# A change to a kernel

A Trainium2 kernel in raw Bass. Each change is traced through the code before it is run; then its result is given, and at the end why.

## The kernel

This version passes the check below. Parts that the changes do not touch are left out, as marked.

~~~python
import concourse.bass as bass
from concourse import mybir
from contextlib import ExitStack
P = 128
SG = 8
def network(nc, a, out, N, E):
    fp32, i32, bf16 = mybir.dt.float32, mybir.dt.int32, mybir.dt.bfloat16
    ALU, ACT = mybir.AluOpType, mybir.ActivationFunctionType
    AX = mybir.AxisListType.X
    PE_ = mybir.EngineType.PE
    SP_ = mybir.EngineType.SP
    D = a["x"].shape[1]
# ... lines 13 to 15 left out
    NR = a["L3_gnn_rule_ids"].shape[0]
    TE = -(-E // P)
    TN = -(-N // P)
    SLOTS = -(-(TE + TN - 1) // (2 * SG)) * 2 * SG
    G = SLOTS // SG
    SC = -(-SLOTS // P)
    NT = TN + 1
    assert NT % 2 == 0 and SLOTS - (TE + TN - 1) <= 1 and G % 2 == 0
    M = NT // 2
    C = NT * D
# ... lines 26 to 29 left out
    with ctx:
        def sb(name, shape, dt=fp32):
            return ctx.enter_context(nc.sbuf_tensor(name, shape, dt))
        def sem(name):
            return ctx.enter_context(nc.semaphore(name))
        def dram(name, shape, dt=fp32):
            return nc.dram_tensor(name, shape, dt, kind="Internal").ap()
        pack_d = dram("edge_pack", (TE, 4 * P), i32)
        dst_d = dram("dst_shifted", (TE + 1, P), i32)
        ea_d = dram("edge_attr_padded", (TE * P, ED))
        table0_d = dram("table0", (NT * P, R0 * D))
# ... lines 41 to 46 stand in the diff
        def early(rows_, shape, dt=fp32):
            n = 1
            for k in shape:
                n *= k
            x = flat[0:rows_, taken[0]:taken[0] + n]
            taken[0] += n
            assert taken[0] <= SLOTS * D
            if dt != fp32:
                x = x.bitcast(dt)
            if len(shape) == 1:
                return x
            names = "abcd"[:len(shape)]
            return x.rearrange(f"p ({' '.join(names)}) -> p {' '.join(names)}", **dict(zip(names, shape)))
        ident = sb("ident", [P, P])
# ... lines 61 to 66 stand in the diff
        zero_i = early(1, [P], i32)
        w0 = early(P, [R0, D])
# ... lines 69 to 73 left out
        w1c = early(P, [4, D])
# ... lines 75 to 91 left out
        def row(name):
            return rows[:, ROWS.index(name), :].unsqueeze(1).broadcast_to([P, NT, D])
# ... lines 94 to 105 left out
        drel = sb("drel", [P, SLOTS])
        idx0 = early(P, [SLOTS], i32)
        idx1 = early(P, [SLOTS], i32)
        idx3 = sb("idx3", [P, SLOTS], i32)
        seg_start = sb("seg_start", [P, SC, P])
        seg_end = sb("seg_end", [P, SC, P])
# ... lines 112 to 134 stand in the diff
        msg = sb("msg", [P, 2, SG, D])
        stage = early(P, [4, R0 * D])
        base = sb("base", [P, SC * P])
        rule_e = sb("rule_e", [P, SC * P, NR])
        pack = early(P, [SC, 4, P], i32)
# ... lines 140 to 145 stand in the diff
        tp = [ps[:, 2048:2560], ps[:, 2560:3072]]
        eb = [ps[:, 3072:3584], ps[:, 3584:4096]]
        def rows_in(t, q):
            return t.rearrange("p a b -> p (a b)")[:, q * SC * P:(q + 1) * SC * P].rearrange("p (c k) -> p c k", c=SC)
        keep_s, keep_e, open_s, open_e, f1, f2, f3 = [rows_in(t[:, :, :], q) for t, q in ((u, 0), (u, 1), (u, 2), (v, 0), (v, 1), (v, 2), (hT, 0))]
        prob = oh[:, :, :, :].rearrange("p b s k -> p (b s k)").rearrange("p (r c k) -> p r c k", r=NR, c=SC)
# ... lines 152 to 158 stand in the diff
        carry_col = sb("carry_col", [P, SC, NR])
        def products(x, w=D):
            return x.rearrange("p (q y) -> p q y", q=2)[:, :, 0:M * w].rearrange("p q (m d) -> p q m d", d=w)
        def by_parity(t):
            return t.rearrange("p (m q) d -> p q m d", q=2)
        def row2(name):
            return rows[:, ROWS.index(name), :].unsqueeze(1).unsqueeze(1).broadcast_to([P, 2, M, D])
        def tiles(x):
            return x[:, 0:C].rearrange("p (t d) -> p t d", t=NT)
        S = {}
        def s(name):
            if name not in S:
                S[name] = sem(name)
# ... lines 172 to 181 stand in the diff
            n = [nc.snap(word & ((1 << NBITS) - 1), min_val=0, max_val=NT - 1)]
            for j in range(SG - 1):
                n.append(nc.snap(n[-1] + ((word >> (NBITS + j)) & 1), min_val=0, max_val=NT - 1))
            return n
        def tables(eng, l, half):
            for b in range(4):
                half(l, 0, b, l == 0)
            with eng.Fori(1, NT // 4) as it:
                for b in range(4):
# ... lines 191 to 206 stand in the diff
        WEIGHTS = []
        def weight(dst, src):
# ... lines 209 to 231 left out
        def _(sp):
# ... lines 233 to 247 left out
            for d, w in WEIGHTS:
                sp.dma_start(d, w).then_inc(s("weights"), 16)
            sp.dma_start(ea_d[0:E, :].rearrange("(p k) d -> p (k d)", p=16), a["edge_attr_32"].rearrange("(p k) d -> p (k d)", p=16)).then_inc(s("ea_scratch"), 16)
            sp.dma_start(ea_d[E:TE * P, :].rearrange("n d -> (n d)").unsqueeze(0), zeros[0:1, :].unsqueeze(1).broadcast_to([1, (TE * P - E) * ED // 512, 512])).then_inc(s("ea_scratch"), 16)
            def table_out(l, n, b, table):
                sp.wait_ge(s("tabA"), NT * l + n + 1)
                sp.wait_ge(s("tabB"), NT * l + n + 1)
                sp.dma_start(table[bass.ds(n * P, P), :], stage[:, b, :]).then_inc(tab[b], 16)
            def tables_out(l, table):
                with sp.Fori(0, NT // 4) as it:
                    for b in range(4):
                        table_out(l, 4 * it + b, b, table)
# ... lines 260 to 280 stand in the diff
            sp.wait_ge(s("stored"), 32)
        @block.gpsimd
# ... lines 283 to 288 stand in the diff
                                    pattern=[[-1, P]], channel_multiplier=1).then_inc(s("const"), 1)
            pool.wait_ge(s("init"), INIT)
            dflat = dst_d.rearrange("t k -> (t k)")
            pool.dma_start(dflat[0:1].unsqueeze(0), fill_i[0:1, 0:1]).then_inc(s("scratch_fill"), 16)
            pool.dma_start(dflat[E + 1:(TE + 1) * P].unsqueeze(0), fill_i[0:1, 0:(TE + 1) * P - E - 1]).then_inc(s("scratch_fill"), 16)
# ... lines 294 to 296 left out
            for c in range(SC):
                n = min(P, SLOTS - c * P)
                at_ = bass.IndirectOffsetOnAxis(ap=slot_ti[0:n, c:c + 1], axis=0)
                nc.gpsimd.indirect_dma_start(pack[0:n, c, :, :].rearrange("p a k -> p (a k)"), None, pack_d[:, :], at_).then_inc(s("packed"), 16)
                nc.gpsimd.indirect_dma_start(dprev[0:n, c, :], None, dst_d[:, :], at_).then_inc(s("packed"), 16)
                nc.gpsimd.indirect_dma_start(dnext[0:n, c, :], None, dst_d[:, :], at_, element_offset=2).then_inc(s("packed"), 16)
# ... lines 303 to 325 stand in the diff
            chain = [0]
            def link(ins):
                chain[0] += 1
                ins.then_inc(s("dve"), 1)
                dve.wait_ge(s("dve"), chain[0])
# ... lines 331 to 334 left out
            V.memset(xs[:, TN - 1:NT, :], 0.0).then_inc(s("init"), 1)
            V.memset(w1c[:], 0.0).then_inc(s("init"), 1)
            V.memset(pack[:, SC - 1, :, :], 0).then_inc(s("init"), 1)
            V.memset(dprev[:, SC - 1, :], 0).then_inc(s("init"), 1)
            V.memset(dnext[:, SC - 1, :], 0).then_inc(s("init"), 1)
            V.memset(dst_rows[:, SC - 1, :], 0).then_inc(s("init"), 1)
# ... lines 341 to 347 stand in the diff
            V.tensor_tensor(reach[:], reach[:], slot_t[:], ALU.add).then_inc(s("reach"), 1)
            dve.wait_ge(s("reach_row"), 1)
# ... lines 350 to 354 left out
            V.tensor_scalar(slot_n128[:], slot_n[:], float(P), None, ALU.mult).then_inc(s("slot_t"), 1)
# ... lines 356 to 365 left out
            src_, dst_, t16, t8 = (pack[:, :, j, :] for j in range(4))
            link(V.scalar_tensor_tensor(work[0], src_, float(R0), t16, ALU.mult, ALU.add))
            link(V.tensor_copy(work[1], src_))
# ... lines 369 to 375 stand in the diff
            for seg, other in ((seg_start, dprev), (seg_end, dnext)):
# ... lines 377 to 381 left out
            dve.sem_inc(s("tables_made"), 1)
# ... lines 383 to 385 left out
            dve.sem_inc(s("wT_sb"), 1)
            sums = [0]
# ... lines 388 to 416 stand in the diff
            def table_half(l, q, b, first=False):
# ... lines 418 to 421 left out
                if l == 0:
                    V.tensor_copy(stage[:, b, 0:512], acc[:, (b % 2) * 1024:(b % 2) * 1024 + 512]).then_inc(s("tabA"), 1)
                else:
                    V.tensor_tensor(stage[:, b, :].rearrange("p (r q d) -> p r q d", q=2, d=D)[:, :, 1, :],
# ... lines 426 to 439 stand in the diff
            link(V.tensor_scalar(rcnt[:], cnt[:], 1.0, None, ALU.max))
            link(V.reciprocal(rcnt[:], rcnt[:]))
# ... lines 442 to 487 stand in the diff
            dve.wait_ge(s("rel_ps"), 1)
            dve.wait_ge(s("rule_ps"), 1)
            V.tensor_copy(ruleT[:], aux[0:D, 512:512 + NR]).then_inc(s("rule_sb"), 1)
            link(V.tensor_scalar(rel_key[:], aux[:, 0:R3 * D].rearrange("p (r d) -> p r d", r=R3), 1.0 / D, None, ALU.mult))
            link(V.tensor_tensor(rel_key[:], rel_key[:], rows[:, ROWS.index("L3_gnn_Wk_bias"), :].unsqueeze(1).broadcast_to([P, R3, D]), ALU.add))
# ... lines 493 to 525 stand in the diff
            def run_column(t, k):
# ... lines 527 to 600 left out
            V.tensor_scalar(f1[:], f1[:], 1.0 / NR, None, ALU.mult).then_inc(s("sm"), 1)
            dve.wait_ge(s("sm_ps"), steps[0] + 1)
            link(V.tensor_copy(base[:], aux[:, 0:L]))
# ... lines 604 to 627 stand in the diff
                A.activation(std[:], var[:], ACT.Sqrt).then_inc(s("std"), 1)
            def take_transposed(dest):
                for m in range(0, M, 4):
                    n = min(4, M - m)
                    act.wait_ge(s("T_ps"), moved[0] + 1)
                    A.copy(dest[:, m:m + n, :], tp[moved[0] % 2][:, 0:n * P].rearrange("p (m k) -> p m k", m=n)).then_inc(s("T_sb"), 1)
                    moved[0] += 1
            def table_half(l, q, b, first=False):
# ... lines 636 to 639 left out
                if l == 0:
                    A.copy(stage[:, b, 512:1024], acc[:, (b % 2) * 1024 + 512:(b % 2) * 1024 + 1024]).then_inc(s("tabB"), 1)
# ... lines 642 to 651 stand in the diff
            root()
# ... lines 653 to 688 stand in the diff
        @block.tensor
        def _(pe):
            T = nc.tensor
# ... lines 692 to 698 stand in the diff
            last.then_inc(s("reach_row"), 1)
            pe.wait_ge(s("slot_t"), 1)
            for c in range(SC):
                last = T.transpose(aux[0:1, 512 + c * P:512 + (c + 1) * P], slot_n[:, c:c + 1], ident[:])
            last.then_inc(s("rows_ps"), 1)
            pe.wait_ge(s("work"), 1)
            for j in range(4):
                for c in range(SC):
                    last = T.transpose(aux[:, 512 * j + c * P:512 * j + (c + 1) * P], work[j][:, c, :], ident[:])
                last.then_inc(s("work_T"), 1)
# ... lines 709 to 712 left out
            def node_transposes(src, signal, count):
                pe.wait_ge(s(signal), count)
                for m in range(0, M, 4):
                    if moved[0] >= 2:
                        pe.wait_ge(s("T_sb"), moved[0] - 1)
                    for j in range(m, min(M, m + 4)):
                        last = T.transpose(tp[moved[0] % 2][:, (j - m) * P:(j - m + 1) * P], src[:, 2 * j:2 * j + 2, :].rearrange("p t d -> p (t d)"), ident[:])
# ... lines 720 to 731 left out
            def table_ps(l, n):
# ... lines 733 to 737 left out
                at_ = (n % 2) * 1024
                if l == 0:
                    for r in range(2):
                        last = T.matmul(acc[:, at_ + 512 * r:at_ + 512 * r + 512], lhs, w0[hf].rearrange("p r d -> p (r d)")[:, 512 * r:512 * r + 512], start=True, stop=True)
                else:
                    T.matmul(acc[:, at_:at_ + 512], lhs, wr3[hf].rearrange("p r d -> p (r d)"), start=True, stop=True)
                    last = T.matmul(acc[:, at_ + 512:at_ + 512 + D], lhs, wk1[hf], start=True, stop=True)
                last.then_inc(s("tab_ps"), 1)
# ... lines 746 to 748 left out
            def sum_into_nodes(b, n, rows_, counts=False):
                for j in range(SG):
                    last = T.matmul(acc[:, bass.ds(n[j] * D, D)], oh[:, b, j, :], rows_[:, j, :], start=False, stop=True, skip_group_check=True)
                    if counts:
# ... lines 753 to 774 stand in the diff
                table_ps(0, n)
# ... lines 776 to 786 left out
            node_products((acc, D, [(hT, w1ab[:, 0, :])]), (aux, D, [(hT, w1ab[:, 1, :])]))
# ... lines 788 to 830 stand in the diff
            node_products((acc, D, [(hT, w3[:, 0, :]), (uT, w3[:, 1, :])]))
# ... lines 832 to 835 left out
            for r in range(R3):
                last = T.matmul(aux[:, r * D:(r + 1) * D], rel_sum[0:D, r:r + 1].broadcast_to([D, P]), wk2[:], start=True, stop=True)
            last.then_inc(s("rel_ps"), 1)
            pe.wait_ge(s("rule_rows"), 16)
            T.matmul(aux[0:D, 512:512 + NR], rule_rows[:], ident[0:NR, 0:NR], start=True, stop=True).then_inc(s("rule_ps"), 1)
            pe.wait_ge(s("rule_sb"), 1)
            T.matmul(aux[:, 1024:1024 + NR], wk3[:].rearrange("p q d -> p (q d)"), ruleT[:], start=True, stop=True).then_inc(s("rule_ps"), 1)
# ... lines 843 to 846 left out
            pe.wait_ge(s("qn"), 3)
            for n in range(NT):
# ... lines 849 to 872 stand in the diff
                    T.transpose(acc[:, r * SC * P + c * P:r * SC * P + (c + 1) * P], rule_e[:, c * P:(c + 1) * P, r], ident[:])
                for e in range(2):
                    at_ = 512 + e * SC * P + c * P
                    last = T.transpose(aux[0:NR, at_:at_ + P], row_keep[:, e, c, :], ident[:])
            last.then_inc(s("sm_ps"), 1)
            for j, n in enumerate((1, 1, NR, NR)):
                pe.wait_ge(s("sm"), 2 * j + 2)
                for c in range(SC):
                    last = T.transpose(aux[0:n, 512 + c * P:512 + (c + 1) * P], row_end[:, c, 0:n], ident[:])
                last.then_inc(s("sm_ps"), 1)
                pe.wait_ge(s("sm"), 2 * j + 3)
                for c in range(SC):
                    at_ = c * P + j % 2
                    last = T.matmul(aux[:, 1024 + c * NR:1024 + (c + 1) * NR], carry[:, at_:at_ + P], ident[0:NR, 0:NR], start=True, stop=True)
                last.then_inc(s("sm_ps"), 1)
            pe.wait_ge(s("sm"), 10)
            for c in range(SC):
                last = T.transpose(aux[:, c * P:(c + 1) * P], f1[:, c, :], ident[:])
            last.then_inc(s("sm_ps"), 1)
            clear_sums()
            with pe.Fori(0, G // 2) as it:
# ... lines 894 to 900 stand in the diff
       "L2_gnn_w1", "L2_gnn_b1", "L2_gnn_w2", "L2_gnn_b2", "L2_gnn_w3", "L2_gnn_b3", "L2_gnn_w4", "L2_gnn_b4", "L2_gnn_gamma", "L2_gnn_beta",
       "L3_gnn_rule_ids", "L3_gnn_W_r", "L3_gnn_Wq_w", "L3_gnn_Wq_bias", "L3_gnn_Wk_w", "L3_gnn_Wk_bias", "L3_gnn_rule_emb", "L3_gnn_bias",
# ... lines 903 to 914 left out
~~~

## The check

Each version is built for the chip and then run in the instruction-level simulator with its race detector on. The run must end, and the outputs must be finite and agree with the reference within bounds. A version can fail by a data race, a semaphore race, a deadlock, NaN or inf, wrong values, a read of memory that it has not written, or a refusal by the build. The simulator fills memory that was never written with NaN and refuses most reads of bytes that still belong to an earlier tile.

## Change 1, to the kernel above

~~~diff
--- before.py
+++ after.py
@@ -41,6 +41,7 @@
         table1_d = dram("table1", (NT * P, D))
         table2_d = dram("table2", (NT * P, D))
         table3_d = dram("table3", (NT * P, R3 * 2 * D))
+        drel_d = dram("slot_node", (SLOTS, P), bf16)
         values = sb("values", [P, SLOTS, D])
         flat = values[:, :, :].rearrange("p s d -> p (s d)")
         taken = [0]
@@ -61,6 +62,8 @@
         ident_h = sb("ident_h", [P, P], bf16)
         iota_n = sb("iota_n", [P, P])
         iota_slot = sb("iota_slot", [P, SC])
+        iota_p = sb("iota_p", [P, 1])
+        carry_room = sb("carry_room", [P, 3 * SC * P])
         zeros = sb("zeros", [P, 512])
         ones = sb("ones", [P, 1])
         fill_i = early(1, [2 * P], i32)
@@ -112,23 +115,24 @@
         valid = sb("valid", [P, SC, P])
         xs = sb("xs", [P, NT, D])
         h = sb("h", [P, NT, D])
-        u = sb("u", [P, NT, D])
-        v = sb("v", [P, NT, D])
+        uvT = sb("uvT", [P, 3 * C])
+        u = uvT[:, 0:C].rearrange("p (t d) -> p t d", d=D)
+        v = uvT[:, C:2 * C].rearrange("p (t d) -> p t d", d=D)
+        hT = uvT[:, 2 * C:3 * C].rearrange("p (m k) -> p m k", k=P)
         mean = sb("mean", [P, NT])
         var = sb("var", [P, NT])
         std = sb("std", [P, NT])
         cnt = sb("cnt", [P, NT])
         rcnt = sb("rcnt", [P, NT])
-        hT = sb("hT", [P, M, P])
         uT = early(P, [M, P])
         qn = sb("qn", [P, 3, NT, D + NR], bf16)
-        idx_ring = sb("idx_ring", [P, 2, SG], i32)
-        got = sb("got", [P, 2, SG, 2 * D])
-        got1 = [got[:, b, :, :].rearrange("p s d -> p (s d)")[:, 0:SG * D].rearrange("p (s d) -> p s d", s=SG) for b in range(2)]
+        RING = 4
+        got1 = early(P, [RING, SG, D])
+        got3 = uvT[:, 0:RING * SG * 2 * D].rearrange("p (b s d) -> p b s d", b=RING, s=SG)
         oh = sb("oh", [P, 2, SG, P])
         oh_bytes = sb("oh_bytes", [P, 2 * SG * P])
         half = SG * P
-        ohb = oh_bytes[:, 0:half].bitcast(bf16).rearrange("p (b s k) -> p b s k", b=2, s=SG)
+        drow = oh_bytes[:, 0:half].bitcast(bf16).rearrange("p (b s k) -> p b s k", b=2, s=SG)
         ohT = oh_bytes[:, half:2 * half].bitcast(bf16).rearrange("p (b s k) -> p b s k", b=2, s=SG)
         ea = early(P, [2, SG * ED])
         eaT = early(P, [2, 2, P])
@@ -140,6 +144,7 @@
         dprev = early(P, [SC, P], i32)
         dnext = early(P, [SC, P], i32)
         work = [early(P, [SC, P]) for _ in range(4)]
+        drel_rows = early(P, [SC, P // 2]).bitcast(bf16)
         ps = ctx.enter_context(nc.psum_tensor("ps", [P, 4096], fp32))
         acc = ps[:, 0:2048]
         aux = ps[:, 2048:4096]
@@ -152,7 +157,7 @@
         total = oh_bytes[:, :].rearrange("p (r c k) -> p r c k", r=NR, c=SC)
         row_keep = sb("row_keep", [P, 2, SC, NR])
         row_end = sb("row_end", [P, SC, NR])
-        idle = got[:, :, :, :].rearrange("p b s d -> p (b s d)")
+        idle = carry_room[:, :]
         carry_keep = idle[0:NR, 0:2 * SC * P].rearrange("r (e l) -> r e l", e=2)
         carry_pen = idle[0:1, 2 * SC * P:3 * SC * P]
         carry = msg[:, :, :, :].rearrange("p b s d -> p (b s d)")[0:NR, 0:SC * P + 1]
@@ -172,10 +177,13 @@
             return S[name]
         for name in ("init", "const", "scratch", "x_in", "weights", "dst_in", "dve"):
             s(name)
-        gat = [s("gathered0"), s("gathered1")]
+        gat = [s(f"gathered{b}") for b in range(RING)]
+        drows = [s("drow_in0"), s("drow_in1")]
         eas = [s("ea_in0"), s("ea_in1")]
         tab = [s(f"table_out{b}") for b in range(4)]
         INIT = 11
+        NB = G // RING
+        assert G % RING == 0
         def slot_tiles(engine, g):
             word = nc.values_load(n_row[0:1, bass.ds(g, 1)], engines=[engine], min_val=0, max_val=(1 << (NBITS + SG - 1)) - 1,
                                   skip_runtime_bounds_check_because="counted on the chip from the destinations")
@@ -191,16 +199,14 @@
                     half(l, it, b)
             for n in range(NT // 4 * 4, NT):
                 half(l, n // 4, n % 4)
-        def skewed(eng, before, after):
-            before(0, 0)
-            with eng.Fori(0, G // 2 - 1) as it:
-                before(it, 1)
-                after(it, 0)
-                before(it + 1, 0)
-                after(it, 1)
-            before(G // 2 - 1, 1)
-            after(G // 2 - 1, 0)
-            after(G // 2 - 1, 1)
+        def groups(eng, step):
+            with eng.Fori(0, NB - 1) as it:
+                for b in range(RING):
+                    step(RING * it + b, b, G)
+            for b in range(RING):
+                step(RING * (NB - 1) + b, b, RING - b)
+        def landed(eng, l, g, b):
+            eng.wait_ge(gat[b], (l * NB + 1) * PER + (g - b) * (PER // RING))
         NW = 0
         block = ctx.enter_context(nc.Block())
         PER = SG * 16
@@ -260,21 +266,33 @@
                 for n in range(NT // 4 * 4, NT):
                     table_out(l, n, n % 4, table)
             tables_out(0, table0_d)
-            for l, (src_, table) in enumerate(((h, table1_d), (u, table2_d))):
+            sp.wait_ge(s("work"), 1)
+            sp.dma_start(drel_d[0:(SC - 1) * P, :].rearrange("(c p) k -> p c k", p=P), drel_rows[:, 0:SC - 1, :]).then_inc(s("drel_out"), 16)
+            sp.dma_start(drel_d[(SC - 1) * P:SLOTS, :], drel_rows[0:SLOTS - (SC - 1) * P, SC - 1, :]).then_inc(s("drel_out"), 16)
+            sp.wait_ge(s("drel_out"), 32)
+            for l, (src_, table) in enumerate(((h[:], table1_d), (u, table2_d))):
                 sp.wait_ge(s("plain_table"), l + 1)
-                sp.dma_start(table.rearrange("(t p) d -> p t d", p=P), src_[:]).then_inc(s("plain_table_out"), 16)
+                sp.dma_start(table.rearrange("(t p) d -> p t d", p=P), src_).then_inc(s("plain_table_out"), 16)
             def ea_in(g, b):
                 n = slot_tiles(SP_, g)
                 t = [nc.snap(g * SG + j - n[j], min_val=0, max_val=TE - 1) for j in range(SG)]
                 sp.wait_ge(s("eaT_ps"), g + 1)
                 for j in range(SG):
                     sp.dma_start(ea[:, b, j * ED:(j + 1) * ED], ea_d[bass.ds(t[j] * P, P), :]).then_inc(eas[b], 16)
+            def drow_in(k, g, b):
+                sp.wait_ge(s("ohT"), k * G + g + 1)
+                sp.dma_start(drow[:, b], drel_d[bass.ds(g * SG, SG), :].rearrange("t k -> (t k)").unsqueeze(0).broadcast_to([P, SG * P])
+                             .rearrange("p (s k) -> p s k", s=SG)).then_inc(drows[b], 16)
             sp.wait_ge(s("ea_scratch"), 32)
             sp.wait_ge(s("n_row"), 1)
             with sp.Fori(0, G // 2) as it:
                 for b in range(2):
+                    drow_in(0, 2 * it + b, b)
                     ea_in(2 * it + b, b)
             tables_out(1, table3_d)
+            with sp.Fori(0, G // 2) as it:
+                for b in range(2):
+                    drow_in(1, 2 * it + b, b)
             sp.wait_ge(s("x_done"), 1)
             sp.dma_start(out[0:(TN - 1) * P, :].rearrange("(t p) d -> p t d", p=P), xs[:, 0:TN - 1, :]).then_inc(s("stored"), 16)
             sp.dma_start(out[(TN - 1) * P:N, :], xs[0:NLAST, TN - 1, :]).then_inc(s("stored"), 16)
@@ -283,6 +301,7 @@
         def _(pool):
             nc.gpsimd.iota(iota_n[:], pattern=[[1, P]], base=0, channel_multiplier=0, allow_small_or_imprecise_dtypes=True).then_inc(s("const"), 1)
             nc.gpsimd.iota(iota_slot[:], pattern=[[P, SC]], base=0, channel_multiplier=1, allow_small_or_imprecise_dtypes=True).then_inc(s("const"), 1)
+            nc.gpsimd.iota(iota_p[:], pattern=[[1, 1]], base=0, channel_multiplier=1, allow_small_or_imprecise_dtypes=True).then_inc(s("const"), 1)
             nc.gpsimd.memset(ident[:], 0.0).then_inc(s("ident0"), 1)
             pool.wait_ge(s("ident0"), 1)
             nc.gpsimd.affine_select(out=ident[:], in_=ident[:], compare_op=ALU.not_equal, fill=1.0, base=0,
@@ -303,23 +322,31 @@
             pool.wait_ge(s("weights"), NW)
             nc.gpsimd.indirect_dma_start(rule_rows[:], None, a["L3_gnn_rule_emb"][:, :],
                                          bass.IndirectOffsetOnAxis(ap=rule_ids[:, 0:1], axis=0)).then_inc(s("rule_rows"), 16)
-            def gather(l, table, dest):
-                with pool.Fori(0, G // 2) as it:
-                    for b in range(2):
-                        pool.wait_ge(s("idx"), l * G + 2 * it + b + 1)
-                        pool.sem_inc(s("gathers_begun"), 1)
-                        for j in range(SG):
-                            nc.gpsimd.indirect_dma_start(dest(b, j), None, table, bass.IndirectOffsetOnAxis(ap=idx_ring[:, b, j:j + 1], axis=0)).then_inc(gat[b], 16)
+            def gather(l, g, table, dest, idx):
+                b = g % RING
+                for j in range(SG):
+                    at_ = bass.IndirectOffsetOnAxis(ap=idx[:, g * SG + j:g * SG + j + 1], axis=0)
+                    nc.gpsimd.indirect_dma_start(dest[:, b, j, :], None, table, at_).then_inc(gat[b], 16)
+            pool.wait_ge(s("tables_made"), 1)
             for b in range(4):
                 pool.wait_ge(tab[b], 16 * len(range(b, NT, 4)))
-            gather(0, table0_d.rearrange("n (r d) -> (n r) d", d=D), lambda b, j: got1[b][:, j, :])
-            pool.wait_ge(s("plain_table_out"), 16)
-            gather(1, table1_d[:, :], lambda b, j: got1[b][:, j, :])
-            pool.wait_ge(s("plain_table_out"), 32)
-            gather(2, table2_d[:, :], lambda b, j: got1[b][:, j, :])
+            for g in range(G):
+                if g >= RING:
+                    pool.wait_ge(s("used"), g - RING + 3)
+                gather(0, g, table0_d.rearrange("n (r d) -> (n r) d", d=D), got1, idx0)
+            for l, table in ((1, table1_d), (2, table2_d)):
+                pool.wait_ge(s("plain_table_out"), 16 * l)
+                for g in range(G):
+                    if g >= RING:
+                        pool.wait_ge(s("used"), l * G + g - RING + 3)
+                    gather(l, g, table[:, :], got1, idx1)
             for b in range(4):
                 pool.wait_ge(tab[b], 32 * len(range(b, NT, 4)))
-            gather(3, table3_d.rearrange("n (r d) -> (n r) d", d=2 * D), lambda b, j: got[:, b, j, :])
+            for g in range(G):
+                if g >= RING:
+                    pool.wait_ge(s("scored"), g - RING + 3)
+                    pool.wait_ge(s("values"), g - RING + 1)
+                gather(3, g, table3_d.rearrange("n (r d) -> (n r) d", d=2 * D), got3, idx3)
         @block.vector
         def _(dve):
             V = nc.vector
@@ -341,7 +368,7 @@
             V.memset(base[:, SLOTS:], 0.0).then_inc(s("init"), 1)
             link(V.memset(rule_e[:, SLOTS:, :], 0.0))
             dve.wait_ge(s("dst_in"), 32)
-            dve.wait_ge(s("const"), 3)
+            dve.wait_ge(s("const"), 4)
             link(V.tensor_scalar(reach_i[:], dst_rows[:, :, P - 1], 7, None, ALU.arith_shift_right))
             link(V.tensor_tensor(reach[:], reach_i[:], iota_slot[:], ALU.add))
             link(V.tensor_scalar(slot_t[:], iota_slot[:], float(TE - 1), 1e6, ALU.is_ge, ALU.mult))
@@ -369,7 +396,7 @@
             link(V.scalar_tensor_tensor(work[2], src_, float(R3), t8, ALU.mult, ALU.add))
             for c in range(SC):
                 link(V.tensor_scalar(work[3][:, c, :], dst_[:, c, :], slot_n128[:, c:c + 1], None, ALU.subtract))
-            dve.sem_inc(s("work"), 1)
+            V.tensor_copy(drel_rows, work[3]).then_inc(s("work"), 1)
             link(V.tensor_scalar(valid[:], work[3], 0.0, None, ALU.is_ge))
             link(V.tensor_scalar(seg_start[:], work[3], float(P - 1), None, ALU.is_le))
             link(V.tensor_tensor(valid[:], valid[:], seg_start[:], ALU.mult))
@@ -388,29 +415,27 @@
             def normed(x, name=None):
                 link(V.tensor_reduce(mean[:], x, AX, ALU.add))
                 link(V.tensor_scalar(mean[:], mean[:], 1.0 / D, None, ALU.mult))
-                link(V.tensor_tensor(v[:], x, mean[:].unsqueeze(2).broadcast_to([P, NT, D]), ALU.subtract))
-                link(V.tensor_tensor(u[:], v[:], v[:], ALU.mult))
-                link(V.tensor_reduce(var[:], u[:], AX, ALU.add))
+                link(V.tensor_tensor(v, x, mean[:].unsqueeze(2).broadcast_to([P, NT, D]), ALU.subtract))
+                link(V.tensor_tensor(u, v, v, ALU.mult))
+                link(V.tensor_reduce(var[:], u, AX, ALU.add))
                 V.tensor_scalar(var[:], var[:], 1.0 / D, EPS, ALU.mult, ALU.add).then_inc(s("var"), 1)
                 sums[0] += 1
                 dve.wait_ge(s("std"), sums[0])
                 link(V.reciprocal(std[:], std[:]))
             def pre_norm():
                 normed(xs[:])
-                V.scalar_tensor_tensor(h[:], v[:], 0.0, std[:].unsqueeze(2).broadcast_to([P, NT, D]), ALU.max, ALU.mult).then_inc(s("h"), 1)
-            def build_onehots(l, g, b):
-                dests = [ohb] * (l in (2, 3)) + [oh] * (l != 3)
-                for dest in dests:
-                    last = V.tensor_tensor(dest[:, b], iota_n[:].unsqueeze(1).broadcast_to([P, SG, P]),
-                                           drel[:, bass.ds(g * SG, SG)].unsqueeze(2).broadcast_to([P, SG, P]), ALU.is_equal)
-                last.then_inc(s("oh"), 1)
+                V.scalar_tensor_tensor(h[:], v, 0.0, std[:].unsqueeze(2).broadcast_to([P, NT, D]), ALU.max, ALU.mult).then_inc(s("h"), 1)
+            def onehots(g, b):
+                V.tensor_tensor(oh[:, b], iota_n[:].unsqueeze(1).broadcast_to([P, SG, P]),
+                                drel[:, bass.ds(g * SG, SG)].unsqueeze(2).broadcast_to([P, SG, P]), ALU.is_equal).then_inc(s("oh"), 1)
+            def onehots_T(k, g, b):
+                dve.wait_ge(drows[b], (k * G // 2 + 1) * 16 + (g - b) * 8)
+                V.tensor_scalar(ohT[:, b], drow[:, b], iota_p[:, 0:1], None, ALU.is_equal).then_inc(s("ohT"), 1)
             def three_parts(x, rest, cols, signal):
                 link(V.tensor_copy(qn[:, 0, :, cols], x))
                 link(V.tensor_tensor(rest, x, qn[:, 0, :, cols], ALU.subtract))
                 link(V.tensor_copy(qn[:, 1, :, cols], rest))
                 V.tensor_tensor(qn[:, 2, :, cols], rest, qn[:, 1, :, cols], ALU.subtract).then_inc(s(signal), 1)
-            def stage_indices(idx, g, b):
-                V.tensor_copy(idx_ring[:, b, :], idx[:, bass.ds(g * SG, SG)]).then_inc(s("idx"), 1)
             dve.wait_ge(s("x_in"), 32)
             pre_norm()
             evens = [0]
@@ -426,14 +451,14 @@
                                     acc[:, (b % 2) * 1024 + 512:(b % 2) * 1024 + 512 + D].unsqueeze(1).broadcast_to([P, R3, D]),
                                     rel_key[:], ALU.add).then_inc(s("tabA"), 1)
             tables(dve, 0, table_half)
-            def simple_loop(l, idx):
+            def simple_loop(l):
                 with dve.Fori(0, G // 2) as it:
                     for b in range(2):
                         g = 2 * it + b
                         dve.wait_ge(s("used"), l * G + g + 1)
-                        stage_indices(idx, g, b)
-                        build_onehots(l, g, b)
-            simple_loop(0, idx0)
+                        onehots(g, b)
+            dve.sem_inc(s("ohT"), 2)
+            simple_loop(0)
             dve.wait_ge(s("used"), 2 + G)
             link(V.tensor_tensor(xs[:], xs[:], tiles(acc), ALU.add))
             link(V.tensor_copy(cnt[:], acc[:, C:C + NT]))
@@ -442,46 +467,48 @@
             pre_norm()
             dve.wait_ge(s("h"), 2)
             dve.sem_inc(s("plain_table"), 1)
-            simple_loop(1, idx1)
+            simple_loop(1)
             dve.wait_ge(s("used"), 2 + 2 * G)
-            V.tensor_tensor(u[:], tiles(acc), rcnt[:].unsqueeze(2).broadcast_to([P, NT, D]), ALU.mult).then_inc(s("u"), 1)
+            V.tensor_tensor(u, tiles(acc), rcnt[:].unsqueeze(2).broadcast_to([P, NT, D]), ALU.mult).then_inc(s("u"), 1)
             dve.wait_ge(s("node_mm"), 1 * M)
-            link(V.tensor_tensor(by_parity(u[:]), products(acc), row2("L1_gnn_b_l"), ALU.add))
-            V.tensor_scalar(v[:], u[:], 0.0, None, ALU.min).then_inc(s("elu_in"), 1)
-            link(V.scalar_tensor_tensor(u[:], u[:], 0.0, xs[:], ALU.max, ALU.add))
+            link(V.tensor_tensor(by_parity(u), products(acc), row2("L1_gnn_b_l"), ALU.add))
+            V.tensor_scalar(v, u, 0.0, None, ALU.min).then_inc(s("elu_in"), 1)
+            link(V.scalar_tensor_tensor(u, u, 0.0, xs[:], ALU.max, ALU.add))
             dve.wait_ge(s("elu_exp"), 1)
-            link(V.scalar_tensor_tensor(xs[:], v[:], -1.0, u[:], ALU.add, ALU.add))
+            link(V.scalar_tensor_tensor(xs[:], v, -1.0, u, ALU.add, ALU.add))
             pre_norm()
             dve.wait_ge(s("node_mm"), 2 * M)
-            V.tensor_copy(by_parity(u[:]), products(acc)).then_inc(s("plain_table"), 1)
-            link(V.tensor_tensor(by_parity(v[:]), products(aux), row2("L2_gnn_b1"), ALU.add))
-            three_parts(v[:], v[:], slice(0, D), "qn")
-            def before2(k, b):
-                g = 2 * k + b
+            V.tensor_copy(by_parity(u), products(acc)).then_inc(s("plain_table"), 1)
+            link(V.tensor_tensor(by_parity(v), products(aux), row2("L2_gnn_b1"), ALU.add))
+            three_parts(v, v, slice(0, D), "qn")
+            def before2(g, b):
+                dve.wait_ge(s("eb_ps"), g + 1)
+                onehots_T(0, g, b)
                 dve.wait_ge(s("used"), 2 * G + g + 1)
-                stage_indices(idx1, g, b)
-                build_onehots(2, g, b)
-            def after2(k, b):
-                g = 2 * k + b
-                dve.wait_ge(s("eb_ps"), g + 1)
-                dve.wait_ge(gat[b], 2 * (G // 2) * PER + (k + 1) * PER)
-                V.tensor_tensor(got1[b], eb[b].rearrange("p (s d) -> p s d", s=SG), got1[b], ALU.add).then_inc(s("edge_sum"), 1)
-            skewed(dve, before2, after2)
+                onehots(g, b)
+            def step2(g, b, left):
+                if left > 1:
+                    before2(g + 1, (b + 1) % 2)
+                dve.wait_ge(s("eb_ps"), g + 3)
+                landed(dve, 2, g, b)
+                V.tensor_tensor(got1[:, b], eb[b % 2].rearrange("p (s d) -> p s d", s=SG), got1[:, b], ALU.add).then_inc(s("edge_sum"), 1)
+            before2(0, 0)
+            groups(dve, step2)
             dve.wait_ge(s("used"), 2 + 3 * G)
-            V.tensor_copy(u[:], tiles(acc)).then_inc(s("u"), 1)
+            V.tensor_copy(u, tiles(acc)).then_inc(s("u"), 1)
             dve.wait_ge(s("node_mm"), 3 * M)
-            link(V.tensor_tensor(v[:], cnt[:].unsqueeze(2).broadcast_to([P, NT, D]), row("L2_gnn_b2"), ALU.mult))
-            V.tensor_tensor(by_parity(u[:]), by_parity(v[:]), products(acc), ALU.add).then_inc(s("u"), 1)
+            link(V.tensor_tensor(v, cnt[:].unsqueeze(2).broadcast_to([P, NT, D]), row("L2_gnn_b2"), ALU.mult))
+            V.tensor_tensor(by_parity(u), by_parity(v), products(acc), ALU.add).then_inc(s("u"), 1)
             dve.wait_ge(s("node_mm"), 4 * M)
-            V.tensor_tensor(by_parity(v[:]), products(acc), row2("L2_gnn_b3"), ALU.add).then_inc(s("silu_in"), 1)
+            V.tensor_tensor(by_parity(v), products(acc), row2("L2_gnn_b3"), ALU.add).then_inc(s("silu_in"), 1)
             dve.wait_ge(s("node_mm"), 5 * M)
             link(V.tensor_tensor(by_parity(h[:]), by_parity(h[:]), products(acc), ALU.add))
             link(V.tensor_tensor(h[:], h[:], row("L2_gnn_b4"), ALU.add))
             normed(h[:])
-            link(V.tensor_tensor(v[:], v[:], std[:].unsqueeze(2).broadcast_to([P, NT, D]), ALU.mult))
-            link(V.tensor_tensor(v[:], v[:], row("L2_gnn_gamma"), ALU.mult))
-            link(V.tensor_tensor(v[:], v[:], row("L2_gnn_beta"), ALU.add))
-            link(V.tensor_tensor(xs[:], xs[:], v[:], ALU.add))
+            link(V.tensor_tensor(v, v, std[:].unsqueeze(2).broadcast_to([P, NT, D]), ALU.mult))
+            link(V.tensor_tensor(v, v, row("L2_gnn_gamma"), ALU.mult))
+            link(V.tensor_tensor(v, v, row("L2_gnn_beta"), ALU.add))
+            link(V.tensor_tensor(xs[:], xs[:], v, ALU.add))
             pre_norm()
             dve.wait_ge(s("weights"), NW)
             V.tensor_reduce(rel_sum[:], wr3[:], AX, ALU.add).then_inc(s("rel_sum"), 1)
@@ -493,33 +520,31 @@
             dve.wait_ge(s("rule_ps"), 2)
             V.tensor_copy(key_rule[:], aux[:, 1024:1024 + NR]).then_inc(s("rule_sb"), 1)
             dve.wait_ge(s("node_mm"), 6 * M)
-            link(V.tensor_tensor(by_parity(u[:]), products(acc), row2("L3_gnn_Wq_bias"), ALU.add))
+            link(V.tensor_tensor(by_parity(u), products(acc), row2("L3_gnn_Wq_bias"), ALU.add))
             dve.sem_inc(s("u"), 1)
-            three_parts(u[:], v[:], slice(0, D), "qn")
+            three_parts(u, v, slice(0, D), "qn")
             dve.wait_ge(s("node_mm"), 7 * M)
             dve.wait_ge(s("qn"), 2)
             link(V.tensor_copy(by_parity(v[:, :, 0:NR]), products(acc, NR)))
             three_parts(v[:, :, 0:NR], v[:, :, 0:NR], slice(D, D + NR), "qn")
             tables(dve, 1, table_half)
-            def before3(k, b):
-                g = 2 * k + b
-                dve.wait_ge(s("values"), g + 1)
-                dve.wait_ge(s("scored"), g + 1)
-                dve.wait_ge(s("used"), 3 * G + g + 1)
-                stage_indices(idx3, g, b)
-                build_onehots(3, g, b)
-            def after3(k, b):
-                g = 2 * k + b
+            def before3(g, b):
                 dve.wait_ge(s("qr_ps"), g + 1)
-                dve.wait_ge(gat[b], 3 * (G // 2) * PER + (k + 1) * PER)
+                onehots_T(1, g, b)
+            def step3(g, b, left):
+                if left > 1:
+                    before3(g + 1, (b + 1) % 2)
+                dve.wait_ge(s("qr_ps"), g + 3)
+                landed(dve, 3, g, b)
                 for q in range(2):
-                    qr = acc[:, (2 * b + q) * 512:(2 * b + q) * 512 + 4 * (D + NR)].rearrange("p (s d) -> p s d", s=4)
+                    qr = acc[:, (2 * (b % 2) + q) * 512:(2 * (b % 2) + q) * 512 + 4 * (D + NR)].rearrange("p (s d) -> p s d", s=4)
                     V.tensor_copy(rule_e[:, bass.ds(g * SG + 4 * q, 4), :], qr[:, :, D:D + NR])
-                    V.tensor_tensor(msg[:, b, 4 * q:4 * q + 4, :], qr[:, :, 0:D], got[:, b, 4 * q:4 * q + 4, D:2 * D], ALU.mult).then_inc(s("prod"), 1)
+                    V.tensor_tensor(msg[:, b % 2, 4 * q:4 * q + 4, :], qr[:, :, 0:D], got3[:, b, 4 * q:4 * q + 4, D:2 * D], ALU.mult).then_inc(s("prod"), 1)
                 dve.wait_ge(s("prod"), 2 * (g + 1))
-                V.tensor_reduce(base[:, bass.ds(g * SG, SG)], msg[:, b], AX, ALU.add).then_inc(s("scored"), 1)
+                V.tensor_reduce(base[:, bass.ds(g * SG, SG)], msg[:, b % 2], AX, ALU.add).then_inc(s("scored"), 1)
             dve.sem_inc(s("scored"), 2)
-            skewed(dve, before3, after3)
+            before3(0, 0)
+            groups(dve, step3)
             flat3 = lambda t: t.rearrange("p c k -> p (c k)")
             L = SC * P
             BIG = 1e38
@@ -604,24 +629,21 @@
             with dve.Fori(0, G // 2) as it:
                 for b in range(2):
                     g = 2 * it + b
-                    dve.wait_ge(s("used"), 4 * G + g + 1)
-                    build_onehots(4, g, b)
+                    dve.wait_ge(s("used"), 3 * G + g + 1)
+                    onehots(g, b)
                     V.tensor_tensor(msg[:, b], values[:, bass.ds(g * SG, SG), :],
                                     base[:, bass.ds(g * SG, SG)].unsqueeze(2).broadcast_to([P, SG, D]), ALU.mult).then_inc(s("weighed"), 1)
-            dve.wait_ge(s("used"), 2 + 5 * G)
+            dve.wait_ge(s("used"), 2 + 4 * G)
             link(V.tensor_tensor(h[:], tiles(acc), row("L3_gnn_bias"), ALU.add))
             normed(h[:])
-            link(V.tensor_tensor(v[:], v[:], std[:].unsqueeze(2).broadcast_to([P, NT, D]), ALU.mult))
-            link(V.tensor_tensor(v[:], v[:], row("L3_gnn_ln_g"), ALU.mult))
-            link(V.tensor_tensor(v[:], v[:], row("L3_gnn_ln_b"), ALU.add))
-            V.scalar_tensor_tensor(xs[:], v[:], 0.0, xs[:], ALU.max, ALU.add).then_inc(s("x_done"), 1)
+            link(V.tensor_tensor(v, v, std[:].unsqueeze(2).broadcast_to([P, NT, D]), ALU.mult))
+            link(V.tensor_tensor(v, v, row("L3_gnn_ln_g"), ALU.mult))
+            link(V.tensor_tensor(v, v, row("L3_gnn_ln_b"), ALU.add))
+            V.scalar_tensor_tensor(xs[:], v, 0.0, xs[:], ALU.max, ALU.add).then_inc(s("x_done"), 1)
         @block.scalar
         def _(act):
             A = nc.scalar
             roots, moved = [0], [0]
-            act.sem_inc(s("ohT_sb"), 2)
-            act.sem_inc(s("eaT_sb"), 1)
-            act.sem_inc(s("values"), 2)
             def root():
                 roots[0] += 1
                 act.wait_ge(s("var"), roots[0])
@@ -642,10 +664,6 @@
                 else:
                     A.copy(stage[:, b, :].rearrange("p (r q d) -> p r q d", q=2, d=D)[:, :, 0, :],
                            acc[:, (b % 2) * 1024:(b % 2) * 1024 + 512].rearrange("p (r d) -> p r d", d=D)).then_inc(s("tabB"), 1)
-            def onehots_T(l, g, b):
-                for q in range(2):
-                    act.wait_ge(s("ohT_ps"), 2 * ((l - 2) * G + g) + q + 1)
-                    A.copy(ohT[:, b, 4 * q:4 * q + 4, :], tp[q].bitcast(bf16)[:, 0:4 * P].rearrange("p (s k) -> p s k", s=4)).then_inc(s("ohT_sb"), 1)
             root()
             take_transposed(hT)
             tables(act, 0, table_half)
@@ -653,36 +671,36 @@
             take_transposed(hT)
             take_transposed(uT)
             act.wait_ge(s("elu_in"), 1)
-            A.activation(v[:], v[:], ACT.Exp).then_inc(s("elu_exp"), 1)
+            A.activation(v, v, ACT.Exp).then_inc(s("elu_exp"), 1)
             root()
             take_transposed(hT)
-            def before2(k, b):
-                g = 2 * k + b
-                onehots_T(2, g, b)
+            def take_ea(g, b):
                 act.wait_ge(s("eaT_ps"), g + 3)
-                A.copy(eaT[:, b], tp[0][:, 0:2 * P].rearrange("p (q k) -> p q k", q=2)).then_inc(s("eaT_sb"), 1)
-            def after2(k, b):
-                g = 2 * k + b
+                act.wait_ge(s("eb_ps"), g + 1)
+                A.copy(eaT[:, b % 2], tp[b % 2][:, 0:2 * P].rearrange("p (q k) -> p q k", q=2)).then_inc(s("eaT_sb"), 1)
+            def step2(g, b, left):
+                if left > 2:
+                    take_ea(g + 2, b)
                 act.wait_ge(s("edge_sum"), g + 1)
-                A.activation(msg[:, b], got1[b], ACT.Silu).then_inc(s("silu"), 1)
-            skewed(act, before2, after2)
+                act.wait_ge(s("used"), 2 * G + g + 1)
+                A.activation(msg[:, b % 2], got1[:, b], ACT.Silu).then_inc(s("silu"), 1)
+            take_ea(0, 0)
+            take_ea(1, 1)
+            groups(act, step2)
             take_transposed(uT)
             take_transposed(uT)
             act.wait_ge(s("silu_in"), 1)
-            A.activation(u[:], v[:], ACT.Silu).then_inc(s("u"), 1)
+            A.activation(u, v, ACT.Silu).then_inc(s("u"), 1)
             take_transposed(uT)
             root()
             root()
             take_transposed(hT)
             take_transposed(uT)
             tables(act, 1, table_half)
-            def before3(k, b):
-                onehots_T(3, 2 * k + b, b)
-            def after3(k, b):
-                g = 2 * k + b
-                act.wait_ge(gat[b], 3 * (G // 2) * PER + (k + 1) * PER)
-                A.copy(values[:, bass.ds(g * SG, SG), :], got[:, b, :, 0:D]).then_inc(s("values"), 1)
-            skewed(act, before3, after3)
+            def step3(g, b, left):
+                landed(act, 3, g, b)
+                A.copy(values[:, bass.ds(g * SG, SG), :], got3[:, b, :, 0:D]).then_inc(s("values"), 1)
+            groups(act, step3)
             act.wait_ge(s("exp_in"), 1)
             A.activation(prob, prob, ACT.Exp, scale=float(D) ** -0.5).then_inc(s("exp_out"), 1)
             root()
@@ -692,7 +710,9 @@
             moved, mms = [0], [0]
             pe.sem_inc(s("used"), 2)
             pe.sem_inc(s("eaT_ps"), 2)
-            pe.wait_ge(s("const"), 3)
+            pe.sem_inc(s("eb_ps"), 2)
+            pe.sem_inc(s("qr_ps"), 2)
+            pe.wait_ge(s("const"), 4)
             pe.wait_ge(s("reach"), 1)
             for c in range(SC):
                 last = T.matmul(aux[:, c * P:(c + 1) * P], reach[:, c:c + 1].broadcast_to([P, P]), ident[:], start=True, stop=True)
@@ -753,22 +773,12 @@
                         last = T.matmul(acc[:, bass.ds(n[j] + C, 1)], oh[:, b, j, :], ones[:], start=False, stop=True, skip_group_check=True)
                 last.then_inc(s("used"), 1)
             def gathered_sums(l):
-                with pe.Fori(0, G // 2) as it:
-                    for b in range(2):
-                        g = 2 * it + b
-                        n = slot_tiles(PE_, g)
-                        pe.wait_ge(s("oh"), l * G + g + 1)
-                        pe.wait_ge(gat[b], l * (G // 2) * PER + (it + 1) * PER)
-                        sum_into_nodes(b, n, got1[b], counts=(l == 0))
-            def onehots_T(l, g, b):
-                pe.wait_ge(s("oh"), l * G + g + 1)
-                if l == 2:
-                    pe.wait_ge(s("eaT_sb"), g + 1)
-                for q in range(2):
-                    pe.wait_ge(s("ohT_sb"), 2 * ((l - 2) * G + g) + q + 1)
-                    for j in range(4):
-                        last = T.transpose(tp[q].bitcast(bf16)[:, j * P:(j + 1) * P], ohb[:, b, 4 * q + j, :], ident_h[:])
-                    last.then_inc(s("ohT_ps"), 1)
+                def step(g, b, left):
+                    n = slot_tiles(PE_, g)
+                    pe.wait_ge(s("oh"), l * G + g + 1)
+                    landed(pe, l, g, b)
+                    sum_into_nodes(b % 2, n, got1[:, b], counts=(l == 0))
+                groups(pe, step)
             pe.wait_ge(s("wT_sb"), 1)
             node_transposes(h, "h", 1)
             for n in range(NT):
@@ -788,43 +798,36 @@
             pe.wait_ge(s("plain_table"), 2)
             pe.wait_ge(s("qn"), 1)
             clear_sums()
-            def before2(k, b):
-                g = 2 * k + b
-                onehots_T(2, g, b)
-                pe.wait_ge(eas[b], (k + 1) * PER)
-                pe.wait_ge(s("ohT_sb"), 2 * g + 3)
+            def ea_T(g, b):
+                pe.wait_ge(eas[b % 2], PER + (g - b % 2) * (PER // 2))
                 for q in range(2):
-                    last = T.transpose(tp[0][:, q * P:(q + 1) * P], ea[:, b, q * P:(q + 1) * P], ident[:])
+                    last = T.transpose(tp[b % 2][:, q * P:(q + 1) * P], ea[:, b % 2, q * P:(q + 1) * P], ident[:])
                 last.then_inc(s("eaT_ps"), 1)
-            def scatter2(k, b):
-                g = 2 * k + b
+            def edges2(g, b):
                 n = slot_tiles(PE_, g)
-                pe.wait_ge(s("silu"), g + 1)
-                sum_into_nodes(b, n, msg[:, b])
-            def edges2(k, b):
-                g = 2 * k + b
-                n = slot_tiles(PE_, g)
-                pe.wait_ge(s("ohT_sb"), 2 * (g + 1) + 2)
-                pe.wait_ge(s("eaT_sb"), g + 2)
+                pe.wait_ge(s("ohT"), g + 3)
+                pe.wait_ge(s("eaT_sb"), g + 1)
                 for q in range(2):
-                    T.matmul(eb[b][:, 256 * q:256 * q + 256], eaT[:, b, q, :], w1c.rearrange("p s d -> p (s d)"), start=True, stop=False, skip_group_check=True)
+                    T.matmul(eb[b % 2][:, 256 * q:256 * q + 256], eaT[:, b % 2, q, :], w1c.rearrange("p s d -> p (s d)"), start=True, stop=False, skip_group_check=True)
                     for j in range(4 * q, 4 * q + 4):
                         for part in range(3):
-                            last = T.matmul(eb[b][:, j * D:(j + 1) * D], ohT[:, b, j, :], qn[:, part, bass.ds(n[j], 1), 0:D].rearrange("p t d -> p (t d)"), start=False, stop=True, skip_group_check=True)
+                            last = T.matmul(eb[b % 2][:, j * D:(j + 1) * D], ohT[:, b % 2, j, :], qn[:, part, bass.ds(n[j], 1), 0:D].rearrange("p t d -> p (t d)"), start=False, stop=True, skip_group_check=True)
                 last.then_inc(s("eb_ps"), 1)
-            before2(0, 0)
+            def step2(g, b, left):
+                if left > 2:
+                    pe.wait_ge(s("eaT_sb"), g + 1)
+                    ea_T(g + 2, b + 2)
+                if left > 1:
+                    pe.wait_ge(s("edge_sum"), g)
+                    edges2(g + 1, b + 1)
+                n = slot_tiles(PE_, g)
+                pe.wait_ge(s("oh"), 2 * G + g + 1)
+                pe.wait_ge(s("silu"), g + 1)
+                sum_into_nodes(b % 2, n, msg[:, b % 2])
+            ea_T(0, 0)
+            ea_T(1, 1)
             edges2(0, 0)
-            with pe.Fori(0, G // 2 - 1) as it:
-                before2(it, 1)
-                scatter2(it, 0)
-                edges2(it, 1)
-                before2(it + 1, 0)
-                scatter2(it, 1)
-                edges2(it + 1, 0)
-            before2(G // 2 - 1, 1)
-            scatter2(G // 2 - 1, 0)
-            edges2(G // 2 - 1, 1)
-            scatter2(G // 2 - 1, 1)
+            groups(pe, step2)
             node_transposes(u, "u", 2)
             node_products((acc, D, [(uT, w2)]))
             node_transposes(u, "u", 3)
@@ -849,24 +852,20 @@
                 table_ps(1, n)
             pe.wait_ge(s("tabA"), 2 * NT)
             pe.wait_ge(s("tabB"), 2 * NT)
-            with pe.Fori(0, G // 2) as it:
-                for b in range(2):
-                    g = 2 * it + b
-                    onehots_T(3, g, b)
-                    n = slot_tiles(PE_, g)
-                    pe.wait_ge(s("scored"), g + 1)
-                    pe.wait_ge(s("values"), g + 1)
-                    for q in range(2):
-                        pe.wait_ge(s("ohT_sb"), 2 * (G + g) + q + 3)
-                        for j in range(4):
-                            at_ = (2 * b + q) * 512 + j * (D + NR)
-                            for part in range(3):
-                                last = T.matmul(acc[:, at_:at_ + D + NR], ohT[:, b, 4 * q + j, :], qn[:, part, bass.ds(n[4 * q + j], 1), :].rearrange("p t d -> p (t d)"),
-                                                start=(part == 0), stop=(part == 2))
-                    last.then_inc(s("qr_ps"), 1)
-                    pe.sem_inc(s("used"), 1)
+            def step3(g, b, left):
+                n = slot_tiles(PE_, g)
+                pe.wait_ge(s("scored"), g + 1)
+                pe.wait_ge(s("ohT"), G + g + 3)
+                for q in range(2):
+                    for j in range(4):
+                        at_ = (2 * (b % 2) + q) * 512 + j * (D + NR)
+                        for part in range(3):
+                            last = T.matmul(acc[:, at_:at_ + D + NR], ohT[:, b % 2, 4 * q + j, :], qn[:, part, bass.ds(n[4 * q + j], 1), :].rearrange("p t d -> p (t d)"),
+                                            start=(part == 0), stop=(part == 2))
+                last.then_inc(s("qr_ps"), 1)
+            groups(pe, step3)
             pe.wait_ge(s("sm"), 1)
-            pe.wait_ge(s("values"), 2 + G)
+            pe.wait_ge(s("values"), G)
             for c in range(SC):
                 T.transpose(aux[:, c * P:(c + 1) * P], base[:, c * P:(c + 1) * P], ident[:])
                 for r in range(NR):
@@ -894,7 +893,7 @@
                 for b in range(2):
                     g = 2 * it + b
                     n = slot_tiles(PE_, g)
-                    pe.wait_ge(s("oh"), 4 * G + g + 1)
+                    pe.wait_ge(s("oh"), 3 * G + g + 1)
                     pe.wait_ge(s("weighed"), g + 1)
                     sum_into_nodes(b, n, msg[:, b])
 INS = ["x", "src", "dst", "edge_attr_32", "edge_type_16", "edge_type_8", "L0_gnn_weight", "L1_gnn_W_l", "L1_gnn_b_l", "L1_gnn_W_r",
~~~

### Trace

1. Hunks in order.
- DRAM `drel_d` (SLOTS,P) bf16 is added.
- `iota_p` and `carry_room` are added. `u`, `v`, `hT` become views of `uvT`.
- `got` and `idx_ring` go. `got1` is now a 4-slot early tile and `got3` a 4-slot view of `uvT`. `ohb` becomes `drow`, and `drel_rows` is early.
- `idle` moves to `carry_room`. `gat` has four semaphores and `drows` two. `groups` and `landed` replace `skewed`.
- sp writes `drel_d` and runs `drow_in`. Pool gathers are unrolled with static indices.
- DVE: `drel_rows` copy, `onehots`, `onehots_T`, new `before`/`step` for layers 2 and 3, final counts 3G/4G.
- Act: no one-hot copies; `take_ea`, `step2`, `step3`.
- PE: transposes of one-hots go, `ea_T`, `edges2`, `step2`, `step3`; `values` wait becomes G.

2. Sizes. `SG * D` fills a 512 bank, so D=64. `prob` and `total` hold 2048 columns as NR*SC*P, so NR*SC=16. SC is 4 if NR is 4, and the `tp`/`aux` layout agrees. `rows_in(u, 2)` then ends at column 1536, so C>=1536 and 3C>=4608, while `got3` needs 4*8*2*64=4096. It fits. Old `got` took 8 KiB per partition and `carry_room` takes 6 KiB, so space does not grow. `G % RING == 0` depends on the input size, which is not printed.

3. `landed`: PER=128, `PER // RING`=32. For g=b the target is (l*NB+1)*128; for g=b+4 it is 128 more. Can increments of the next group fill a wait? In layers 0 to 2 the gather of g>=4 waits `used` >= l*G+g-1. With the initial 2, that is group g-4 summed, which itself followed its `landed`. Each slot has one group in flight, so a full count means the data landed. Across layers, `plain_table_out` follows `used` 2+G and 2+2G. Closed.

4. Do the gathers see complete indices? `idx0`/`idx1` are early tiles, and `pool.wait_ge(s("tables_made"), 1)` follows their making on DVE (the copies themselves are left out). The old `gathers_begun` increment is gone; no printed line waits for it.

5. `drow` path. `V.tensor_copy(drel_rows, work[3])` increments `work`; sp waits for it, stores rows 0..SLOTS-1 in two parts and waits 32. Bf16 holds 0..127 exactly, and rounding cannot bring an outside value into that range. The value in `ohT[n, e]` is drow[e]==n, as the transpose gave. `iota_p` is a pointer scalar with its own dtype, which the Trainium skill's scalar-operand page allows. `const` is 4 for the extra iota. `drow_in(0,2,0)` waits `ohT`>=3, which is 2+1: slot 0 read. `drow_in(1,0,0)` waits G+1: group G-2 read. DVE waits 16, 32, ... on `drows[b]`. Closed.

6. Layer 2, g=0. PE: `ea_T(0)`, `ea_T(1)`, `edges2(0)` with `ohT`>=3 and `eaT_sb`>=1. sp issues `drow_in(1)` on the initial 2, so `ea_in(1)` comes. Then `step2(0)`: `eaT_sb`>=1, `ea_T(2)` needs `ea_in(2)` behind `drow_in(2)` behind `onehots_T(0)`, already done. `edges2(1)` needs `onehots_T(1)`, which DVE does before its `used` wait. Scatter 0 needs `silu` 1, from `edge_sum` 1, after `eb_ps`>=3, which is 2+edges2(0). No cycle.

7. Layer 2, middle g=9 (b=1): PE `ea_T(11,3)` uses tp[1] after `eaT_sb`>=10, so `take_ea(9)` has read it. `edges2(10,2)` writes eb[0] after `edge_sum`>=9, so group 8 was added. Act's `take_ea(11)` waits `eb_ps`>=12, so edges2(9) has left `eaT[1]`. `msg[1]` is rewritten after `used`>=2G+10, so scatter 7 is done. DVE's `oh[0]` for 10 waits `used`>=2G+11, so scatter 8 is done. The tail has left = 4,3,2,1: `ea_T` for b<=1 ends at G-1, `edges2` for b<=2 ends at G-1. Bank guards hold.

8. Layer 3 loops. PE `step3(g)` waits `scored`>=g+1, meaning reduce g-2 done, so its two banks and `msg[b%2]` are free; DVE waits `qr_ps`>=g+3. `ohT[b]` is rewritten after `qr_ps`>=g+1. Final sums: `oh` has 3G before it, `used` 2+3G; waits 3G+g+1 and 2+4G agree. No deadlock.

9. `got3` on entry: gathers wait for table3 to be stored, hence `table_ps(1)` and PE's `qn`>=3, so `u`, `v`, `hT` have no reader left. Writing `values` over early tiles comes after `landed(act, 3, ...)`, so `stage` and `got1` are finished. Closed.

10. `got3` on exit. Its readers are DVE (`got3[..., D:2*D]`) and Act, `A.copy(values[...], got3[:, b, :, 0:D])`. Who next writes `uvT`? `keep_s, keep_e, open_s, open_e, f1, f2, f3` are all views of `u`, `v`, `hT`. `keep_s` covers columns 0..511 and `keep_e` 512..1023, which is slot 0; `open_s` 1024..1535 lies in slot 1. What orders DVE behind Act's copies of groups G-4..G-1? Pool's last `values` wait is G-4, covering only groups through G-5. The old waits on `values` in `before3` and in PE's loop are deleted. DVE's `scored`, `qr_ps` and `landed` say nothing of Act's copies of groups G-4..G-1.

11. The remaining edge is PE's `pe.wait_ge(s("values"), G)`, which reaches DVE only through `sm_ps`. It stands after `pe.wait_ge(s("sm"), 1)`, so DVE work before the first `sm` increment is not covered. At that point `row_keep` must already be filled, since PE transposes it in the same batch. `row_keep` summarises per row what `keep_s` and `keep_e` hold. The lines that fill them are left out. If the keep rows are made first, DVE writes slot 0 while Act's copy of group G-4 is unordered. In the old kernel this was harmless: `u` was separate from `got`, and only `idle`, presumably filled after `sm_ps`, needed the edge. The Trainium skill's overview page says unsynchronised engines on the same memory are a real hazard.

12. Weighing. Counts, banks, shapes and tails of the new loops close. The one open exposure is the alias of `got3` with the softmax scratch, with Act's last four copies unordered against DVE until `sm_ps`. It turns on unprinted lines, but `row_keep` being due before `sm` 1 makes an early write to `keep_s` probable. The forecast is a data race on `uvT` between Act's last `values` copies and DVE's first softmax writes; if those writes sit after `sm_ps`, the version passes by `pe.wait_ge(s("values"), G)`.

Verdict before the run: it fails with a data race (chance of passing: 43 in 100).

### Result

The version failed with a data race.

~~~text
RaceCondition: Single-core race (core 0)
WRITE(uvT) without proper synchronization with prior op READ(uvT) which is Activation instruction #248, but this WRITE is only synchronized with Activation instructions through #247.
Prior Instruction I-7342 : ACT TensorCopy wait:S[gathered0]>=6656 out=[dt.float32@values_set+24576:[[26624, 128], [1, 512]]] in=[dt.float32@uvT_set:[[4992, 128], [128, 8], [1, 64]]]  update:S[values]++1
Current Instruction I-6716 : DVE TensorScalarPtr out=[dt.float32@uvT_set:[[4992, 128], [1, 512]]] in=[dt.float32@seg_start_set:[[512, 128], [1, 512]], -1, 1] op0=AluOpType.mult reverse0=False op1=AluOpType.add reverse1=False apply_transpose=False is_tensor_scalar_addr=False is_scalar_tensor_tensor=False is_tensor_tensor_scan=False negate_second_output=False  update:S[dve]++1
~~~

## Trying a fix

Steps 10 and 11 found it. The ACT copy reads `uvT` columns 0..511 and fills `values` from 24576, which is group 48 of G=52, or G-4; the DVE write from `seg_start` with -1 and 1 is likely `keep_s`. DVE must wait for all G copies before it.

~~~diff
--- before.py
+++ after.py
@@ -546,4 +546,5 @@
             before3(0, 0)
             groups(dve, step3)
+            dve.wait_ge(s("values"), G)
             flat3 = lambda t: t.rearrange("p c k -> p (c k)")
             L = SC * P
~~~

`values` now starts at 0 and each of Act's G copies adds one, so the wait covers groups G-4 to G-1 in all four slots, before any softmax write. Act's copies need only gathers whose waits concern earlier groups, so no cycle arises. The count is exact and no space is added. The risk left is a second fault in the softmax or weighing phase that this race hid. Chance of passing: 86 in 100.

The patched version passed the check.

The run confirms that the added wait closes the race and adds no deadlock; the patched version was not run on a chip. It cures the fault. "DVE must wait for all G copies before it" is too strong: the named write lies in slot 0 and needs the copies through group G-4, a count of G-3. The other slots need the rest for later scratch writes. Given up is overlap of DVE's first softmax work with Act's last copies. Naming `keep_s` leans on left-out lines. The sentence that the ACT copy reads columns 0..511 is wrong: its pattern `[128, 8], [1, 64]` reads eight runs of 64 columns, 128 apart, within 0..959. The overlap with the write to columns 0..511 is its first four runs.

## Why change 1 failed

The rule is that a wait orders its engine only behind what the increments it counts cover, directly or through another engine. Before the change `got` was a buffer of its own, so the softmax scratch in `u` could not overwrite what Act still had to copy. In the patched version `got3` still lies in `uvT`, and the added wait orders the write. The rule comes from the code and message. A chip is exposed too: the Trainium skill's overview calls unsynchronised access a real hazard, and an early write would corrupt `values`.

The trace in hindsight. Step 10 decided it and holds. Step 11 inferred from `row_keep` being due before `sm` 1 that the keep rows are written early, on left-out lines; the message bears this out. Step 11's account of `idle` being filled after `sm_ps` remains a guess. The open doubt of step 2 is settled by the message: 6656 and the offset 24576 fit G=52, which is divisible by 4. Step 12 called the last four copies unordered. The message names only the first, and those of groups 49 to 51 follow from the same missing edge, likely. The patched version's pass shows no second fault behind the race.

To carry over. When a ring buffer is aliased onto scratch that another engine writes after the loop, check that its first write to each slot is ordered, directly or through another engine, behind that slot's last reader among the last RING groups, because the producer's reuse wait stops at group G-RING-1.
